# A change to a kernel

A Trainium2 kernel in Tile for eight cores. Each change is traced through the code before it is run; then its result is given, and at the end why.

## The inputs

From the reference program:

~~~python
kernel_name = 'mk_decoder_preln_d1_seqx_r4_aaf2dd'
~~~

The reference program's inputs, by name, type and shape, before any split over the cores:

~~~text
x: bfloat16 [4, 512, 512]
ctx_2048: bfloat16 [4, 512, 512]
L0_attn_W_qkv: bfloat16 [512, 1536]
L0_attn_W_out: bfloat16 [512, 512]
L0_attn_b_out: bfloat16 [512]
L0_xattn_Wq: bfloat16 [512, 512]
L0_xattn_Wk: bfloat16 [512, 512]
L0_xattn_Wv: bfloat16 [512, 512]
L0_ffn_router_weight: bfloat16 [512, 64]
L0_ffn_gate_proj: bfloat16 [64, 512, 192]
L0_ffn_up_proj: bfloat16 [64, 512, 192]
L0_ffn_down_proj: bfloat16 [64, 192, 512]
~~~

## The kernel

This version passes the check below.

~~~python
import numpy as np
import ml_dtypes
import concourse.bass as bass
import concourse.tile as tile
from concourse import mybir
F32 = mybir.dt.float32
F16 = mybir.dt.float16
BF = mybir.dt.bfloat16
I32 = mybir.dt.int32
ALU = mybir.AluOpType
AF = mybir.ActivationFunctionType
AX = mybir.AxisListType
ALLC = ("core_a", "core_b", "hbm")
NEG = -60000.0
def input_shard_spec():
    return {
        "x": (("core_a", "core_b"), None, None),
        "ctx_2048": (("core_a", "core_b"), None, None),
        "L0_ffn_gate_proj": (ALLC, None, None),
        "L0_ffn_up_proj": (ALLC, None, None),
        "L0_ffn_down_proj": (ALLC, None, None),
    }
def _consts():
    p = np.arange(128)
    inv = 1.0 / 10000.0 ** (np.arange(0, 32, 2, dtype=np.float64) / 32)
    ang = np.repeat(np.arange(512)[None, :] * inv[:, None], 2, axis=0)
    cos = np.tile(np.cos(ang), (4, 1))
    sin = np.tile(np.sin(ang), (4, 1))
    own = p[:, None] >= p[None, :]
    prev = p[None, :] >= p[:, None]
    full = np.where(np.concatenate([prev, own], 1), 0.0, NEG)
    first = np.where(np.concatenate([np.zeros_like(prev), own], 1), 0.0, NEG)
    half = np.zeros((2, 128, 1024), np.float16)
    for h in range(2):
        pos = np.concatenate([np.arange(128, 256), np.arange(h * 256, h * 256 + 256)])
        half[h, :, 0:384] = cos[:, pos]
        half[h, :, 384:768] = sin[:, pos]
        half[h, :, 768:1024] = full if h else first
    rot = np.zeros((128, 128))
    ev = np.arange(0, 128, 2)
    rot[ev + 1, ev] = -1.0
    rot[ev, ev + 1] = 1.0
    strict = (p[:, None] < p[None, :]) * 1.0
    iota = np.tile(np.arange(16.0)[None], (128, 1))
    c16 = np.concatenate([np.eye(128), rot, full, strict, np.ones((128, 128)), iota, (p[None, :] % 16 == p[:, None]) * 1.0], 1).astype(np.float16)
    msk = (np.arange(8)[None, :] == (p[:, None] // 16)) * 1.0
    par = np.stack([((p // 16) % 2 == k) * 1.0 for k in range(2)], 1)
    tokv = (np.arange(16)[None, :] * 128 + p[:, None]) - 2047.0
    dummy = 2048.0 + np.arange(2)[None, :] * 128 + p[:, None]
    eps = np.tile(np.array([[1e-5, 1e-6]]), (128, 1))
    c32 = np.concatenate([msk, par, tokv, dummy, eps], 1).astype(np.float32)
    return half, c16, c32, np.eye(128).astype(ml_dtypes.bfloat16)
def kernel(tc: tile.TileContext, ins: dict, outs: list) -> None:
    nc = tc.nc
    groups = [list(range(8))]
    half_np, c16_np, c32_np, ib_np = _consts()
    half_d = nc.inline_tensor(half_np, name="k_half")
    c16_d = nc.inline_tensor(c16_np, name="k_c16")
    c32_d = nc.inline_tensor(c32_np, name="k_c32")
    ib_d = nc.inline_tensor(ib_np, name="k_ib")
    XA = nc.dram_tensor("xa_all", [2048, 512], F16)
    OB = nc.dram_tensor("ob_all", [2048, 512], BF)
    PC = nc.dram_tensor("pc_part", [2304, 512], BF)
    x_d, ctx_d = ins["x"], ins["ctx_2048"]
    pid = nc.sync.partition_id()
    half = nc.sync.snap(pid % 2)
    with (
        tc.sbuf_pool(name="const", bufs=1) as C,
        tc.sbuf_pool(name="work", bufs=2) as W,
        tc.sbuf_pool(name="exps", bufs=4) as X,
        tc.sbuf_pool(name="gath", bufs=2) as GP,
        tc.psum_pool(name="psc", bufs=2) as PS,
        tc.psum_pool(name="pmm", bufs=2) as PM,
        tc.psum_pool(name="pav", bufs=2) as PA,
    ):
        nc.scalar.preload_act_table_set("natural_log_exp_and_others")
        xs = C.tile([128, 3, 512], BF, name="xs")
        nc.sync.dma_start(out=xs[:, 1:3, :], in_=x_d[0, bass.ds(half * 256, 256), :].rearrange("(t p) d -> p t d", p=128))
        nc.sync.dma_start(out=xs[:, 0, :], in_=x_d[0, 128:256, :])
        c32 = C.tile([128, c32_np.shape[1]], F32, name="c32")
        nc.scalar.dma_start(out=c32[:], in_=c32_d[:, :])
        c16 = C.tile([128, c16_np.shape[1]], F16, name="c16")
        nc.scalar.dma_start(out=c16[:], in_=c16_d[:, :])
        ib = C.tile([128, 128], BF, name="ib")
        nc.scalar.dma_start(out=ib[:], in_=ib_d[:, :])
        wqkv = C.tile([128, 4, 1536], BF, name="slot_wqkv")
        wq_src = ins["L0_attn_W_qkv"][:, :].rearrange("(k p) f -> p k f", p=128)
        hc_t = C.tile([128, 1024], F16, name="hc_t")
        raw = C.tile([128, 4, 4, 512], BF, name="slot_raw")
        ctx = raw[:, 3]
        wraw = {"Wk": raw[:, 0], "Wv": raw[:, 1], "Wq": raw[:, 2]}
        def load_raw(nm):
            nc.scalar.dma_start(out=wraw[nm], in_=ins["L0_xattn_" + nm][:, :].rearrange("(t p) d -> p t d", p=128))
        nc.sync.dma_start(out=wqkv[:, :, 0:384], in_=wq_src[:, :, 0:384])
        nc.sync.dma_start(out=hc_t[:], in_=half_d[bass.ds(half, 1), :, :].rearrange("o p f -> (o p) f"))
        nc.scalar.dma_start(out=ctx, in_=ctx_d[0, :, :].rearrange("(t p) d -> p t d", p=128))
        nc.sync.dma_start(out=wqkv[:, :, 384:768], in_=wq_src[:, :, 384:768])
        load_raw("Wk")
        nc.sync.dma_start(out=wqkv[:, :, 768:1152], in_=wq_src[:, :, 768:1152])
        nc.sync.dma_start(out=wqkv[:, :, 1152:1536], in_=wq_src[:, :, 1152:1536])
        load_raw("Wv")
        load_raw("Wq")
        bout = C.tile([128, 512], BF, name="bout")
        nc.scalar.dma_start(out=bout[:], in_=ins["L0_attn_b_out"][:].partition_broadcast(128))
        wout = C.tile([128, 4, 512], BF, name="wout")
        nc.sync.dma_start(out=wout[:], in_=ins["L0_attn_W_out"][:, :].rearrange("(t p) d -> p t d", p=128))
        wr = C.tile([128, 4, 64], BF, name="wr")
        nc.sync.dma_start(out=wr[:], in_=ins["L0_ffn_router_weight"][:, :].rearrange("(t p) d -> p t d", p=128))
        wg = C.tile([128, 8, 4, 192], BF, name="wg")
        for e in range(8):
            nc.sync.dma_start(out=wg[:, e], in_=ins["L0_ffn_gate_proj"][e].rearrange("(p k) i -> p k i", k=4))
        zt = C.tile([128, 512], BF, name="zt")
        nc.gpsimd.memset(zt[:], 0.0)
        nc.gpsimd.tensor_tensor(zt[:, 0:8], zt[:, 0:8], zt[:, 8:16], ALU.add)
        nc.sync.dma_start(out=PC[:, :].rearrange("(a p) d -> p a d", p=128), in_=zt[:].unsqueeze(1).to_broadcast([128, 18, 512]))
        idf = c16[:, 0:128]
        rotm = c16[:, 128:256]
        mask1 = c16[:, 256:512]
        strict = c16[:, 512:640]
        ones = c16[:, 640:768]
        iota = c16[:, 768:784]
        rep16 = c16[0:16, 784:912]
        msk8 = c32[:, 0:8]
        parm = c32[:, 8:10]
        tokv = c32[:, 10:26]
        dummy = c32[:, 26:28]
        eps5 = c32[:, 28:29]
        eps6 = c32[:, 29:30]
        cosT = hc_t[:, 0:384]
        sinT = hc_t[:, 384:768]
        mask0 = hc_t[:, 768:1024]
        def rsqrt(dst, src, scale, eps):
            nc.scalar.activation(dst, src, AF.Ln, bias=eps, scale=scale)
            nc.scalar.activation(dst, dst, AF.Exp, scale=-0.5)
        def layernorm(dst, src):
            st = W.tile([128, 6], F32, name="ln_st")
            mv = W.tile([128, 2], F32, name="ln_mv")
            rs = W.tile([128, 1], F32, name="ln_rs")
            nc.vector.bn_stats(st[:], src)
            nc.vector.bn_aggr(mv[:], st[:])
            rsqrt(rs[:], mv[:, 1:2], 1.0, eps5)
            nc.vector.tensor_scalar(dst, src, mv[:, 0:1], rs[:], ALU.subtract, ALU.mult)
        xnT = C.tile([128, 4, 384], F16, name="xnT")
        for t in (1, 2, 0):
            xn = W.tile([128, 512], F16, name="xn")
            layernorm(xn[:], xs[:, t, :])
            pt = PM.tile([128, 4, 128], F16, name="mm")
            for k in range(4):
                nc.tensor.transpose(pt[:, k, :], xn[:, k * 128:(k + 1) * 128], idf)
            nc.vector.tensor_copy(xnT[:, :, t * 128:(t + 1) * 128], pt[:])
        xres = C.tile([128, 2, 512], F32, name="xres")
        for t in range(2):
            nc.gpsimd.tensor_tensor(xres[:, t, :], xs[:, 1 + t, :], bout[:], ALU.add)
        wv3 = wqkv[:].rearrange("p k (f c) -> p k f c", c=3)
        qT = C.tile([128, 4, 256], F16, name="qT")
        kT = C.tile([128, 4, 384], F16, name="kT")
        def qkv_units():
            for hc in range(4):
                for c, n0, dst in ((0, 128, qT), (1, 0, kT)):
                    n = 384 - n0
                    pq = PM.tile([128, n], F32, name="mm")
                    for k in range(4):
                        nc.tensor.matmul(pq[:], lhsT=wv3[:, k, hc * 128:(hc + 1) * 128, c], rhs=xnT[:, k, n0:384], start=(k == 0), stop=(k == 3))
                    qs = W.tile([128, n], F16, name="rp_s%d" % c)
                    nc.scalar.copy(qs[:], pq[:])
                    pr = PA.tile([128, n], F32, name="av")
                    nc.tensor.matmul(pr[:], lhsT=rotm, rhs=qs[:], start=True, stop=True)
                    t1 = W.tile([128, n], F16, name="rp_1%d" % c)
                    t2 = W.tile([128, n], F16, name="rp_2%d" % c)
                    nc.gpsimd.tensor_tensor(t1[:], qs[:], cosT[:, n0:384], ALU.mult)
                    nc.vector.tensor_tensor(t2[:], pr[:], sinT[:, n0:384], ALU.mult)
                    nc.vector.tensor_tensor(dst[:, hc, :], t1[:], t2[:], ALU.add)
                    yield
            for t in range(3):
                pv = PM.tile([128, 512], F32, name="mm")
                for k in range(4):
                    nc.tensor.matmul(pv[:], lhsT=xnT[:, k, t * 128:(t + 1) * 128], rhs=wv3[:, k, :, 2], start=(k == 0), stop=(k == 3))
                nc.scalar.copy(vS[:, t, :, 0:32], pv[:].rearrange("p (h d) -> p h d", d=32))
                yield
        vS = C.tile([128, 3, 16, 33], F16, name="vS")
        nc.gpsimd.memset(vS[:, :, :, 32:33], 1.0)
        def load_wu():
            wu = C.tile([128, 8, 4, 192], BF, name="slot_wqkv")
            for e in range(8):
                nc.sync.dma_start(out=wu[:, e], in_=ins["L0_ffn_up_proj"][e].rearrange("(p k) i -> p k i", k=4))
            return wu
        wT = C.tile([128, 4, 4, 512], BF, name="slot_wT")
        def transposed(src, idx):
            dst = wT[:, idx]
            for i2 in range(2):
                pt = PS.tile([128, 2, 4, 128], BF, name="sc")
                for ii in range(2):
                    for o in range(4):
                        i = i2 * 2 + ii
                        nc.tensor.transpose(pt[:, ii, o, :], src[:, o, i * 128:(i + 1) * 128], ib[:])
                (nc.scalar.copy if i2 else nc.vector.tensor_copy)(dst[:, i2 * 2:i2 * 2 + 2, :], pt[:].rearrange("p a o f -> p a (o f)"))
                yield
        def self_attention(qb, x1):
            mask = mask1 if qb else mask0
            o = W.tile([128, 512], F16, name="sa_o")
            for hp in range(2):
                av = PA.tile([128, 8, 33], F32, name="av")
                for gp in range(2):
                    sc = PS.tile([128, 2, 2, 256], F32, name="sc")
                    for gi in range(2):
                        nc.tensor.matmul(sc[:, gi], lhsT=idf, rhs=mask.unsqueeze(1).to_broadcast([128, 2, 256]), start=True, stop=False)
                    for gi in range(2):
                        g = gp * 2 + gi
                        for hi in range(2):
                            hc = hp * 2 + hi
                            nc.tensor.matmul(sc[:, gi, hi, :], lhsT=qT[32 * g:32 * g + 32, hc, qb * 128:qb * 128 + 128], rhs=kT[32 * g:32 * g + 32, hc, qb * 128:qb * 128 + 256], start=False, stop=(hi == 1))
                    nm = W.tile([128, 4], F32, name="sa_nm")
                    scv = sc[:].rearrange("p g h k -> p (g h) k")
                    nc.vector.tensor_reduce(nm[:], scv, axis=AX.X, op=ALU.max)
                    scale = 1.0 / np.sqrt(32.0)
                    nc.vector.tensor_scalar(nm[:], nm[:], -scale, None, ALU.mult)
                    pe = W.tile([128, 4, 256], F16, name="sa_p")
                    for j in range(4):
                        nc.scalar.activation(pe[:, j, :], scv[:, j, :], AF.Exp, bias=nm[:, j:j + 1], scale=scale)
                    pt = PM.tile([128, 8, 128], F16, name="mm")
                    for j in range(8):
                        nc.tensor.transpose(pt[:, j, :], pe[:, j // 2, (j % 2) * 128:(j % 2) * 128 + 128], idf)
                    pT = W.tile([128, 8, 128], F16, name="sa_pT")
                    nc.vector.tensor_copy(pT[:], pt[:])
                    for gi in range(2):
                        for hi in range(2):
                            hh = hi * 4 + gp * 2 + gi
                            head = hp * 8 + hh
                            for b in range(2):
                                nc.tensor.matmul(av[:, hh, :], lhsT=pT[:, (gi * 2 + hi) * 2 + b, :], rhs=vS[:, qb + b, head, :], start=(b == 0), stop=(b == 1))
                    yield
                rc = W.tile([128, 8, 1], F32, name="sa_rc")
                nc.vector.reciprocal(rc[:], av[:, :, 32:33])
                nc.vector.tensor_tensor(o[:, hp * 256:hp * 256 + 256].rearrange("p (h d) -> p h d", d=32), av[:, :, 0:32], rc[:].to_broadcast([128, 8, 32]), ALU.mult)
            pt = PM.tile([128, 4, 128], F16, name="mm")
            for k in range(4):
                nc.tensor.transpose(pt[:, k, :], o[:, k * 128:(k + 1) * 128], idf)
            oT = W.tile([128, 4, 128], F16, name="sa_oT")
            nc.vector.tensor_copy(oT[:], pt[:])
            pp = PM.tile([128, 512], F32, name="mm")
            for k in range(4):
                nc.tensor.matmul(pp[:], lhsT=oT[:, k, :], rhs=wout[:, k, :], start=(k == 0), stop=(k == 3))
            nc.vector.tensor_tensor(x1, pp[:], xres[:, qb, :], ALU.add)
            yield
        def xq(qb, x1, qx):
            xn = W.tile([128, 512], F16, name="xn")
            layernorm(xn[:], x1)
            pt = PM.tile([128, 4, 128], F16, name="mm")
            for k in range(4):
                nc.tensor.transpose(pt[:, k, :], xn[:, k * 128:(k + 1) * 128], idf)
            xT = W.tile([128, 4, 128], F16, name="x2T")
            nc.vector.tensor_copy(xT[:], pt[:])
            yield
            pq = PM.tile([128, 512], F32, name="mm")
            for k in range(4):
                nc.tensor.matmul(pq[:], lhsT=xT[:, k, :], rhs=wqT[:, k, :], start=(k == 0), stop=(k == 3))
            yield
            sq = W.tile([128, 512], F32, name="xq_sq")
            nc.scalar.activation(sq[:], pq[:], AF.Square)
            ss = W.tile([128, 32], F32, name="xq_ss")
            nc.vector.tensor_reduce(ss[:], sq[:].rearrange("p (h d) -> p h d", d=16), axis=AX.X, op=ALU.add)
            rsqrt(ss[:], ss[:], 1.0 / 16, eps6)
            qh = W.tile([128, 512], F16, name="xq_h")
            nc.vector.tensor_tensor(qh[:].rearrange("p (h d) -> p h d", d=16), pq[:].rearrange("p (h d) -> p h d", d=16), ss[:].unsqueeze(2).to_broadcast([128, 32, 16]), ALU.mult)
            pt = PM.tile([128, 4, 128], F16, name="mm")
            for k in range(4):
                nc.tensor.transpose(pt[:, k, :], qh[:, k * 128:(k + 1) * 128], idf)
            for par in range(2):
                nc.vector.tensor_scalar(qx[:, :, par, :], pt[:], parm[:, par:par + 1], None, ALU.mult)
            yield
        kx = C.tile([128, 4, 512], F16, name="kx")
        vx = C.tile([128, 4, 32, 17], F16, name="vx")
        nc.gpsimd.memset(vx[:, :, :, 16:17], 1.0)
        ctxT = wT[:, 0]
        wkvT = [wT[:, 1], wT[:, 2]]
        wqT = wT[:, 3]
        def ctx_units():
            yield from transposed(ctx, 0)
            yield from transposed(wraw["Wk"], 1)
            yield from transposed(wraw["Wv"], 2)
            for t in range(4):
                yield from ctx_tile(t)
            yield from transposed(wraw["Wq"], 3)
        def ctx_tile(t):
            kh = W.tile([128, 512], F16, name="kh")
            for r in range(2):
                pk = PS.tile([128, 512], F32, name="sc")
                for k in range(4):
                    nc.tensor.matmul(pk[:], lhsT=ctxT[:, k, t * 128:(t + 1) * 128], rhs=wkvT[r][:, k, :], start=(k == 0), stop=(k == 3))
                pkv = pk[:].rearrange("p (h d c) -> p h d c", d=16, c=2)
                sq = W.tile([128, 16, 16], F32, name="kx_sq")
                nc.scalar.activation(sq[:], pkv[:, :, :, 0], AF.Square)
                ss = W.tile([128, 16], F32, name="kx_ss")
                nc.vector.tensor_reduce(ss[:], sq[:], axis=AX.X, op=ALU.add)
                rsqrt(ss[:], ss[:], 1.0 / 16, eps6)
                nc.vector.tensor_tensor(kh[:, r * 256:r * 256 + 256].rearrange("p (h d) -> p h d", d=16), pkv[:, :, :, 0], ss[:].unsqueeze(2).to_broadcast([128, 16, 16]), ALU.mult)
                nc.scalar.copy(vx[:, t, r * 16:r * 16 + 16, 0:16], pkv[:, :, :, 1])
                yield
            pt = PS.tile([128, 4, 128], F16, name="sc")
            for k in range(4):
                nc.tensor.transpose(pt[:, k, :], kh[:, k * 128:(k + 1) * 128], idf)
            nc.vector.tensor_copy(kx[:, :, t * 128:(t + 1) * 128], pt[:])
            yield
        def xattention(qb, qx, x1, x2):
            for f in range(4):
                av = PA.tile([128, 8, 17], F32, name="av")
                for gp in range(2):
                    ex = []
                    for cp in range(2):
                        sc = PS.tile([128, 2, 2, 256], F32, name="sc")
                        for gi in range(2):
                            g = gp * 2 + gi
                            for ci in range(2):
                                c = cp * 2 + ci
                                nc.tensor.matmul(sc[:, gi, ci, :], lhsT=kx[32 * g:32 * g + 32, f, c * 128:c * 128 + 128], rhs=qx[32 * g:32 * g + 32, f, :, :], start=True, stop=True)
                        e = X.tile([128, 2, 2, 2, 128], F16, name="ex")
                        nc.scalar.activation(e[:].rearrange("p a b c q -> p (a b c q)"), sc[:].rearrange("p a b q -> p (a b q)"), AF.Exp, scale=0.25)
                        ex.append(e)
                        yield
                    for gi in range(2):
                        for par in range(2):
                            hh = (gp * 2 + gi) * 2 + par
                            for c in range(4):
                                nc.tensor.matmul(av[:, hh, :], lhsT=ex[c // 2][:, gi, c % 2, par, :], rhs=vx[:, c, f * 8 + hh, :], start=(c == 0), stop=(c == 3))
                rc = W.tile([128, 8, 1], F32, name="xa_rc")
                nc.vector.reciprocal(rc[:], av[:, :, 16:17])
                t = W.tile([128, 8, 16], F32, name="xa_t")
                nc.vector.tensor_tensor(t[:], av[:, :, 0:16], rc[:].to_broadcast([128, 8, 16]), ALU.mult)
                nc.gpsimd.tensor_tensor(x2[:, f * 128:(f + 1) * 128], x1[:, f * 128:(f + 1) * 128], t[:].rearrange("p h d -> p (h d)"), ALU.add)
                yield
        def route(qb, xn3):
            pt = PM.tile([128, 4, 128], F16, name="mm")
            for k in range(4):
                nc.tensor.transpose(pt[:, k, :], xn3[:, k * 128:(k + 1) * 128], idf)
            xT = W.tile([128, 4, 128], F16, name="x2T")
            nc.vector.tensor_copy(xT[:], pt[:])
            pl = PM.tile([128, 64], F32, name="mm")
            for k in range(4):
                nc.tensor.matmul(pl[:], lhsT=xT[:, k, :], rhs=wr[:, k, :], start=(k == 0), stop=(k == 3))
            lg = W.tile([128, 64], F32, name="r_lg")
            nc.vector.tensor_copy(lg[:], pl[:])
            m8 = W.tile([128, 8], F32, name="r_m8")
            nc.vector.max(m8[:], lg[:])
            n0 = W.tile([128, 1], F32, name="r_n0")
            nc.vector.tensor_scalar(n0[:], m8[:, 0:1], -1.0, None, ALU.mult)
            e8 = W.tile([128, 8], F32, name="r_e8")
            s8 = W.tile([128, 1], F32, name="r_s8")
            nc.scalar.activation(e8[:], m8[:], AF.Exp, bias=n0[:], accum_out=s8[:])
            ea = W.tile([128, 64], F32, name="r_ea")
            nc.scalar.activation(ea[:], lg[:], AF.Exp, bias=n0[:])
            lr = W.tile([128, 64], F32, name="r_lr")
            nc.vector.match_replace(lr[:], m8[:], lg[:], -3.0e38)
            sel = W.tile([128, 64], F32, name="r_sel")
            nc.vector.tensor_tensor(sel[:], lr[:], lg[:], ALU.not_equal)
            rs = W.tile([128, 1], F32, name="r_rs")
            nc.vector.reciprocal(rs[:], s8[:])
            nc.vector.tensor_scalar(ea[:], ea[:], rs[:], 1e-30, ALU.mult, ALU.max)
            gt = C.tile([128, 64], F32, name="r_g%d" % qb)
            nc.vector.tensor_tensor(gt[:], ea[:], sel[:], ALU.mult)
            return gt
        GA = C.tile([128, 8, 2, 8], F32, name="GA")
        AA = C.tile([128, 8, 2, 512], BF, name="AA")
        XAv = XA[:, :].rearrange("(r b p) d -> r b p d", r=8, b=2)
        with tc.collective(replica_groups=groups, shared_outs=[GA[:], AA[:], OB[:], XA[:, :]], sems=6) as cc:
            s_x0, s_x1, s_g0, s_g1, s_a, s_o = cc.sems
            x1s = [xres[:, b, :] for b in range(2)]
            x2s = x1s
            incs = [None, None]
            qxs = [C.tile([128, 4, 2, 128], F16, name="qx%d" % b) for b in range(2)]
            def head(qb):
                yield from self_attention(qb, x1s[qb])
                yield from xq(qb, x1s[qb], qxs[qb])
            def tail(qb):
                xn3 = C.tile([128, 512], F16, name="xn3_%d" % qb)
                layernorm(xn3[:], x2s[qb])
                ix = cc.remote_dma_broadcast_einops(XAv[:, qb], xn3[:], remote_sem=(s_x0, s_x1)[qb], repeat="R p f -> S R p f")
                yield
                gt = route(qb, xn3)
                ig = cc.remote_dma_broadcast_einops(GA[:, :, qb, :], gt[:].rearrange("p (s e) -> p s e", s=8), remote_sem=(s_g0, s_g1)[qb], rearrange="R p S e -> S p R e")
                incs[qb] = (ix, ig)
                yield
            def run(*streams):
                live = list(streams)
                while live:
                    for st, n in list(live):
                        for _ in range(n):
                            if next(st, StopIteration) is StopIteration:
                                live.remove((st, n))
                                break
            run((qkv_units(), 1), (ctx_units(), 1))
            wu = load_wu()
            h1 = head(1)
            def first(it, n):
                for _ in range(n):
                    next(it)
                    yield
            run((head(0), 1))
            run((xattention(0, qxs[0], x1s[0], x2s[0]), 2), (h1, 1))
            run((xattention(1, qxs[1], x1s[1], x2s[1]), 2), (tail(0), 1))
            run((tail(1), 1))
            for qb in range(2):
                cc.wait_inc((s_g0, s_g1)[qb], incs[qb][1], acquire=[GA[:]])
                cc.wait_inc((s_x0, s_x1)[qb], incs[qb][0], acquire=[XA[:, :]])
            wd = C.tile([96, 8, 2, 512], BF, name="slot_wT")
            for e in range(8):
                nc.sync.dma_start(out=wd[:, e], in_=ins["L0_ffn_down_proj"][e].rearrange("(c p) d -> p c d", p=96))
            gav = GA[:].rearrange("p r b e -> p (r b) e")
            sel = C.tile([128, 16, 8], F16, name="sel")
            nc.vector.tensor_scalar(sel[:], gav, 0.0, None, ALU.is_gt)
            wgt = C.tile([128, 16, 8], F16, name="wgt")
            nc.gpsimd.tensor_copy(wgt[:], gav)
            tkv = C.tile([128, 16, 8], F16, name="tkv")
            nc.gpsimd.tensor_tensor(tkv[:], sel[:], tokv.unsqueeze(2).to_broadcast([128, 16, 8]), ALU.mult)
            pp = PM.tile([128, 16, 8], F32, name="mm")
            nc.tensor.matmul(pp[:], lhsT=strict, rhs=sel[:], start=True, stop=False)
            for j in range(15):
                n = 15 - j
                nc.tensor.matmul(pp[:, j + 1:16, :], lhsT=ones, rhs=sel[:, j:j + 1, :].to_broadcast([128, n, 8]), start=False, stop=(j == 14))
            pi = C.tile([128, 128], I32, name="pi")
            nc.vector.tensor_copy(pi[:], pp[:].rearrange("p j e -> p (j e)"))
            hii = C.tile([128, 128], I32, name="hii")
            nc.vector.tensor_scalar(hii[:], pi[:], 4, None, ALU.logical_shift_right)
            loi = C.tile([128, 128], I32, name="loi")
            nc.vector.tensor_scalar(loi[:], pi[:], 15, None, ALU.bitwise_and)
            hif = C.tile([128, 128], F16, name="hif")
            nc.vector.tensor_copy(hif[:], hii[:])
            lof = C.tile([128, 128], F16, name="lof")
            nc.vector.tensor_copy(lof[:], loi[:])
            iob = iota.unsqueeze(1).to_broadcast([128, 128, 16])
            oh = C.tile([128, 4, 128, 16], F16, name="slot_raw")
            ohl = oh[:, 0]
            nc.vector.tensor_tensor(ohl, lof[:].unsqueeze(2).to_broadcast([128, 128, 16]), iob, ALU.is_equal)
            ohh = oh[:, 1]
            nc.vector.tensor_tensor(ohh, hif[:].unsqueeze(2).to_broadcast([128, 128, 16]), iob, ALU.is_equal)
            rr = oh[:, 2:4]
            nc.vector.tensor_tensor(rr[:, 0], ohh, tkv[:].rearrange("p j e -> p (j e)").unsqueeze(2).to_broadcast([128, 128, 16]), ALU.mult)
            nc.vector.tensor_tensor(rr[:, 1], ohh, wgt[:].rearrange("p j e -> p (j e)").unsqueeze(2).to_broadcast([128, 128, 16]), ALU.mult)
            pt16 = PM.tile([16, 8, 2, 16], F32, name="mm")
            for e in range(8):
                for j in range(16):
                    nc.tensor.matmul(pt16[:, e], lhsT=ohl[:, j * 8 + e, :], rhs=rr[:, :, j * 8 + e, :], start=(j == 0), stop=(j == 15))
            t16 = C.tile([16, 256], F16, name="t16")
            nc.vector.tensor_copy(t16[:], pt16[:].rearrange("p e t h -> p (e t h)"))
            pw = PM.tile([128, 8, 2, 16], F32, name="mm")
            nc.tensor.matmul(pw[:].rearrange("p e t h -> p (e t h)"), lhsT=rep16, rhs=t16[:], start=True, stop=True)
            tw = C.tile([128, 32, 8], F32, name="tw")
            nc.vector.tensor_tensor(tw[:], pw[:].rearrange("p e t (h a) -> p (e t h) a", a=8), msk8.unsqueeze(1).to_broadcast([128, 32, 8]), ALU.mult)
            slots = C.tile([128, 8, 2, 2], F32, name="slots")
            nc.vector.tensor_reduce(slots[:].rearrange("p e t h -> p (e t h)"), tw[:], axis=AX.X, op=ALU.add)
            gidx = C.tile([128, 8, 2], I32, name="gidx")
            tokf = C.tile([128, 8, 2], F32, name="tokf")
            nc.vector.tensor_scalar(tokf[:], slots[:, :, 0, :], 2047.0, None, ALU.add)
            nc.vector.tensor_copy(gidx[:], tokf[:])
            val = C.tile([128, 8, 2], F32, name="val")
            nc.vector.tensor_scalar(val[:], slots[:, :, 1, :], 0.0, None, ALU.is_gt)
            dm = dummy.unsqueeze(1).to_broadcast([128, 8, 2])
            nc.vector.tensor_tensor(tokf[:], tokf[:], dm, ALU.subtract)
            nc.vector.tensor_tensor(tokf[:], tokf[:], val[:], ALU.mult)
            sidx = C.tile([128, 8, 2], I32, name="sidx")
            nc.vector.tensor_tensor(sidx[:], tokf[:], dm, ALU.add)
            def gather(e):
                xe = GP.tile([128, 2, 512], F16, name="xe")
                for h in range(2):
                    nc.gpsimd.indirect_dma_start(out=xe[:, h, :], out_offset=None, in_=XA[:, :], in_offset=bass.IndirectOffsetOnAxis(ap=gidx[:, e, h:h + 1], axis=0))
                return xe
            prev = []
            for e in range(8):
                xe = gather(e)
                pt = PM.tile([128, 4, 2, 128], F16, name="mm")
                for h in range(2):
                    xv = xe[:, h, :].rearrange("p (d k) -> p k d", k=4)
                    for k in range(4):
                        nc.tensor.transpose(pt[:, k, h, :], xv[:, k, :], idf)
                xeT = GP.tile([128, 4, 256], F16, name="xeT")
                nc.vector.tensor_copy(xeT[:], pt[:].rearrange("p k h s -> p k (h s)"))
                gu = PS.tile([128, 2, 2, 256], F32, name="sc")
                for w, ws in ((0, wg), (1, wu)):
                    for c in range(2):
                        for k in range(4):
                            nc.tensor.matmul(gu[0:96, w, c, :], lhsT=ws[:, e, k, c * 96:(c + 1) * 96], rhs=xeT[:, k, :], start=(k == 0), stop=(k == 3))
                sg = GP.tile([96, 2, 256], F32, name="sg")
                nc.scalar.activation(sg[:], gu[0:96, 0], AF.Silu)
                hT = GP.tile([96, 2, 256], BF, name="hT")
                nc.vector.tensor_tensor(hT[:], sg[:], gu[0:96, 1], ALU.mult)
                cur = []
                for h in range(2):
                    py = PA.tile([128, 512], F32, name="av")
                    for c in range(2):
                        nc.tensor.matmul(py[:], lhsT=hT[:, c, h * 128:(h + 1) * 128], rhs=wd[:, e, c, :], start=(c == 0), stop=(c == 1))
                    yt = GP.tile([128, 512], BF, name="yt%d" % h)
                    if h == 0:
                        nc.scalar.mul(yt[:], py[:], slots[:, e, 1, h:h + 1])
                    else:
                        nc.vector.tensor_scalar(yt[:], py[:], slots[:, e, 1, h:h + 1], None, ALU.mult)
                    i = nc.gpsimd.indirect_dma_start(out=PC[:, :], out_offset=bass.IndirectOffsetOnAxis(ap=sidx[:, e, h:h + 1], axis=0), in_=yt[:], in_offset=None, compute_op=ALU.add)
                    if cur:
                        tc.declare_no_dep(i.ins, cur[0].ins, reason="slots of one expert are distinct tokens")
                    cur.append(i)
            ia = cc.remote_dma_broadcast_einops(AA[:], PC[0:2048, :].rearrange("(s b p) d -> s p b d", s=8, b=2), remote_sem=s_a, rearrange="R S p b d -> S p R b d")
            cc.wait_inc(s_a, ia, acquire=[AA[:]])
            fin = C.tile([128, 2, 512], BF, name="fin")
            for b in range(2):
                pf = PM.tile([128, 512], F32, name="mm")
                for r in range(8):
                    nc.tensor.matmul(pf[:], lhsT=ib[:], rhs=AA[:, r, b, :], start=(r == 0), stop=(r == 7))
                nc.vector.tensor_tensor(fin[:, b, :], pf[:], x2s[b], ALU.add)
            io = cc.remote_dma_broadcast_einops(OB[:, :].rearrange("(r b p) d -> r p b d", r=8, b=2), fin[:], remote_sem=s_o, repeat="R p b d -> S R p b d")
            cc.wait_inc(s_o, io, acquire=[OB[:, :]])
        outv = outs[0][:, :, :].rearrange("n s d -> (n s) d")
        for q in range(4):
            nc.sync.dma_start(out=outv[q * 512:(q + 1) * 512], in_=OB[q * 512:(q + 1) * 512])
~~~

## The check

Each version is built for the chip and then run in the instruction-level simulator with its race detector on. The run must end, and the outputs must be finite and agree with the reference within bounds. A version can fail by a data race, a semaphore race, a deadlock, NaN or inf, wrong values, a read of memory that it has not written, or a refusal by the build. The simulator fills memory that was never written with NaN and refuses most reads of bytes that still belong to an earlier tile. Tile gives a tile its slot at its first write; tiles of one tag take their slots in the order in which the code first writes them, while other ready work may be reordered; a deadlock over slots is found when the kernel is built.

## Change 1, to the kernel above

~~~diff
--- before.py
+++ after.py
@@ -47,8 +47,7 @@
     par = np.stack([((p // 16) % 2 == k) * 1.0 for k in range(2)], 1)
     tokv = (np.arange(16)[None, :] * 128 + p[:, None]) - 2047.0
     dummy = 2048.0 + np.arange(2)[None, :] * 128 + p[:, None]
-    eps = np.tile(np.array([[1e-5, 1e-6]]), (128, 1))
-    c32 = np.concatenate([msk, par, tokv, dummy, eps], 1).astype(np.float32)
+    c32 = np.concatenate([msk, par, tokv, dummy], 1).astype(np.float32)
     return half, c16, c32, np.eye(128).astype(ml_dtypes.bfloat16)
 def kernel(tc: tile.TileContext, ins: dict, outs: list) -> None:
     nc = tc.nc
@@ -124,8 +123,11 @@
         parm = c32[:, 8:10]
         tokv = c32[:, 10:26]
         dummy = c32[:, 26:28]
-        eps5 = c32[:, 28:29]
-        eps6 = c32[:, 29:30]
+        epst = C.tile([128, 2], F32, name="epst")
+        nc.vector.memset(epst[:, 0:1], 1e-5)
+        nc.vector.memset(epst[:, 1:2], 1e-6)
+        eps5 = epst[:, 0:1]
+        eps6 = epst[:, 1:2]
         cosT = hc_t[:, 0:384]
         sinT = hc_t[:, 384:768]
         mask0 = hc_t[:, 768:1024]
@@ -198,36 +200,30 @@
         def self_attention(qb, x1):
             mask = mask1 if qb else mask0
             o = W.tile([128, 512], F16, name="sa_o")
+            scale = 1.0 / np.sqrt(32.0)
             for hp in range(2):
                 av = PA.tile([128, 8, 33], F32, name="av")
-                for gp in range(2):
-                    sc = PS.tile([128, 2, 2, 256], F32, name="sc")
-                    for gi in range(2):
-                        nc.tensor.matmul(sc[:, gi], lhsT=idf, rhs=mask.unsqueeze(1).to_broadcast([128, 2, 256]), start=True, stop=False)
-                    for gi in range(2):
-                        g = gp * 2 + gi
-                        for hi in range(2):
-                            hc = hp * 2 + hi
-                            nc.tensor.matmul(sc[:, gi, hi, :], lhsT=qT[32 * g:32 * g + 32, hc, qb * 128:qb * 128 + 128], rhs=kT[32 * g:32 * g + 32, hc, qb * 128:qb * 128 + 256], start=False, stop=(hi == 1))
-                    nm = W.tile([128, 4], F32, name="sa_nm")
-                    scv = sc[:].rearrange("p g h k -> p (g h) k")
-                    nc.vector.tensor_reduce(nm[:], scv, axis=AX.X, op=ALU.max)
-                    scale = 1.0 / np.sqrt(32.0)
-                    nc.vector.tensor_scalar(nm[:], nm[:], -scale, None, ALU.mult)
-                    pe = W.tile([128, 4, 256], F16, name="sa_p")
+                for g in range(4):
+                    sc = PM.tile([128, 2, 256], F32, name="mm")
+                    ms = W.tile([128, 2, 256], F32, name="sa_ms")
+                    nm = W.tile([128, 2], F32, name="sa_nm")
+                    pe = W.tile([128, 2, 256], F16, name="sa_p")
+                    for hi in range(2):
+                        hc = hp * 2 + hi
+                        nc.tensor.matmul(sc[:, hi, :], lhsT=qT[32 * g:32 * g + 32, hc, qb * 128:qb * 128 + 128], rhs=kT[32 * g:32 * g + 32, hc, qb * 128:qb * 128 + 256], start=True, stop=True)
+                    for hi in range(2):
+                        nc.vector.tensor_tensor_reduce(out=ms[:, hi, :], in0=sc[:, hi, :], in1=mask, scale=-scale, scalar=3.0e38, op0=ALU.add, op1=ALU.min, accum_out=nm[:, hi:hi + 1])
+                        nc.scalar.activation(pe[:, hi, :], ms[:, hi, :], AF.Exp, bias=nm[:, hi:hi + 1], scale=-1.0)
+                    yield
+                    pt = PM.tile([128, 4, 128], F16, name="mm")
                     for j in range(4):
-                        nc.scalar.activation(pe[:, j, :], scv[:, j, :], AF.Exp, bias=nm[:, j:j + 1], scale=scale)
-                    pt = PM.tile([128, 8, 128], F16, name="mm")
-                    for j in range(8):
                         nc.tensor.transpose(pt[:, j, :], pe[:, j // 2, (j % 2) * 128:(j % 2) * 128 + 128], idf)
-                    pT = W.tile([128, 8, 128], F16, name="sa_pT")
+                    pT = W.tile([128, 4, 128], F16, name="sa_pT")
                     nc.vector.tensor_copy(pT[:], pt[:])
-                    for gi in range(2):
-                        for hi in range(2):
-                            hh = hi * 4 + gp * 2 + gi
-                            head = hp * 8 + hh
-                            for b in range(2):
-                                nc.tensor.matmul(av[:, hh, :], lhsT=pT[:, (gi * 2 + hi) * 2 + b, :], rhs=vS[:, qb + b, head, :], start=(b == 0), stop=(b == 1))
+                    for hi in range(2):
+                        hh = hi * 4 + g
+                        for b in range(2):
+                            nc.tensor.matmul(av[:, hh, :], lhsT=pT[:, hi * 2 + b, :], rhs=vS[:, qb + b, hp * 8 + hh, :], start=(b == 0), stop=(b == 1))
                     yield
                 rc = W.tile([128, 8, 1], F32, name="sa_rc")
                 nc.vector.reciprocal(rc[:], av[:, :, 32:33])
@@ -283,19 +279,19 @@
             yield from transposed(wraw["Wq"], 3)
         def ctx_tile(t):
             kh = W.tile([128, 512], F16, name="kh")
+            pk = PS.tile([128, 2, 512], F32, name="sc")
             for r in range(2):
-                pk = PS.tile([128, 512], F32, name="sc")
                 for k in range(4):
-                    nc.tensor.matmul(pk[:], lhsT=ctxT[:, k, t * 128:(t + 1) * 128], rhs=wkvT[r][:, k, :], start=(k == 0), stop=(k == 3))
-                pkv = pk[:].rearrange("p (h d c) -> p h d c", d=16, c=2)
-                sq = W.tile([128, 16, 16], F32, name="kx_sq")
-                nc.scalar.activation(sq[:], pkv[:, :, :, 0], AF.Square)
-                ss = W.tile([128, 16], F32, name="kx_ss")
-                nc.vector.tensor_reduce(ss[:], sq[:], axis=AX.X, op=ALU.add)
-                rsqrt(ss[:], ss[:], 1.0 / 16, eps6)
-                nc.vector.tensor_tensor(kh[:, r * 256:r * 256 + 256].rearrange("p (h d) -> p h d", d=16), pkv[:, :, :, 0], ss[:].unsqueeze(2).to_broadcast([128, 16, 16]), ALU.mult)
-                nc.scalar.copy(vx[:, t, r * 16:r * 16 + 16, 0:16], pkv[:, :, :, 1])
-                yield
+                    nc.tensor.matmul(pk[:, r], lhsT=ctxT[:, k, t * 128:(t + 1) * 128], rhs=wkvT[r][:, k, :], start=(k == 0), stop=(k == 3))
+            pkv = pk[:].rearrange("p r (h d c) -> p (r h) d c", d=16, c=2)
+            sq = W.tile([128, 32, 16], F32, name="kx_sq")
+            nc.scalar.activation(sq[:], pkv[:, :, :, 0], AF.Square)
+            ss = W.tile([128, 32], F32, name="kx_ss")
+            nc.vector.tensor_reduce(ss[:], sq[:], axis=AX.X, op=ALU.add)
+            rsqrt(ss[:], ss[:], 1.0 / 16, eps6)
+            nc.vector.tensor_tensor(kh[:].rearrange("p (h d) -> p h d", d=16), pkv[:, :, :, 0], ss[:].unsqueeze(2).to_broadcast([128, 32, 16]), ALU.mult)
+            nc.scalar.copy(vx[:, t, :, 0:16], pkv[:, :, :, 1])
+            yield
             pt = PS.tile([128, 4, 128], F16, name="sc")
             for k in range(4):
                 nc.tensor.transpose(pt[:, k, :], kh[:, k * 128:(k + 1) * 128], idf)
@@ -387,15 +383,12 @@
                             if next(st, StopIteration) is StopIteration:
                                 live.remove((st, n))
                                 break
-            run((qkv_units(), 1), (ctx_units(), 1))
+            def lead():
+                yield from qkv_units()
+                yield from head(0)
+            run((lead(), 2), (ctx_units(), 1))
             wu = load_wu()
-            h1 = head(1)
-            def first(it, n):
-                for _ in range(n):
-                    next(it)
-                    yield
-            run((head(0), 1))
-            run((xattention(0, qxs[0], x1s[0], x2s[0]), 2), (h1, 1))
+            run((xattention(0, qxs[0], x1s[0], x2s[0]), 1), (head(1), 1))
             run((xattention(1, qxs[1], x1s[1], x2s[1]), 2), (tail(0), 1))
             run((tail(1), 1))
             for qb in range(2):
~~~

### Trace

1. The diff, in order.
   - `_consts`: `eps` leaves `c32`, which shrinks from 30 to 28 columns.
   - `epst` [128,2] F32 in pool C, two VectorE memsets; `eps5`/`eps6` point into it.
   - `self_attention`: loops over four `g` instead of two `gp`. `sc` moves from PS tag "sc" to PM tag "mm" as [128,2,256] F32; the mask is added by `tensor_tensor_reduce` into the new `ms`; `nm` is [128,2], `pe` [128,2,256], `pt` and `pT` [128,4,128]; two yields per `g`.
   - `ctx_tile`: one `pk` [128,2,512] F32 in tag "sc"; `kx_sq` and `kx_ss` double; one yield replaces the two inside the `r` loop.
   - Schedule: `lead()` = `qkv_units` then `head(0)`, run 2:1 with `ctx_units`; `xattention(0)` against `head(1)` at 1:1; `first` removed.

2. Constants. Columns: msk 8, par 2, tokv 16, dummy 2, which is 28. The remaining slices end at `c32[:, 26:28]`. The load uses `c32_np.shape[1]`, so it shrinks too. `epst` columns 0 and 1 are both memset before `layernorm` first uses `eps5`. All 128 partitions are covered and the values are unchanged. This hunk closes.

3. PSUM sizes. Tag "sc" stays at 4 KiB (2 banks) x 2 bufs = 4 banks; `pk` is 2*512*4 = 4096 bytes, the same. "mm" is 2 KiB x 2 = 2 banks; the new `sc` is 2*256*4 = 2048 bytes, one bank. "av" takes 2 banks. The total is 8 banks, as the Trainium skill's PSUM page gives. Each `pk[:, r]` is 512 fp32, exactly one bank. SBUF grows by `ms` (4 KiB over two bufs) and `kx_sq` (2 KiB), while `pe` and `pT` give back 2 KiB each; growth is small.

4. Does dropping the mask matmul break accumulation? Each score matmul is now `start=True, stop=True` over its own 256 columns. For hi=1 the start clears the bank's bits, but hi=0 has finished and only its data is read. The PSUM page says that bits are cleared, not data, so hi=0's scores survive.

5. Arithmetic of the reduce: `scale=-scale`, `op0=ALU.add`, `op1=ALU.min`, seed 3.0e38. Read as (in0 + in1)*scale with a running min, `ms` = -(s+mask)/sqrt(32) and `nm` = min = -max. The activation computes exp(-ms + nm) = exp(scaled score - max), the same softmax numerator. A masked column gives about +10607 in `ms`, so exp goes to 0. Only `sc` is in PSUM, `mask` and the outputs are in SBUF, so the one-PSUM-input limit on VectorE holds. Both mask halves are 256 wide, matching `sc[:, hi, :]`.

6. Head indexing. Old `hh = hi*4 + gp*2 + gi`, new `hh = hi*4 + g` with g = gp*2+gi: identical. `pT` index `hi*2 + b` matches transpose j, where `pe[:, j // 2]` is hi and j%2 is b. For g=3, hi=1: hh=7 and head hp*8+7. Correct.

7. `ctx_tile` shapes. `"p r (h d c) -> p (r h) d c"`: 512/32 = 16 h per r, so 32 heads; `kh` takes 32*16 = 512 columns and `vx[:, t, :, 0:16]` takes all 32. r=0 maps to heads 0-15 as before. Correct.

8. Slots under interleaving. `lead` uses "mm" and "av", `ctx_units` uses "sc" only. Within `lead`, `sc` then `pt` then the next `sc` rotate through two slots, each read before the next is needed. In the next run, `xattention(0)` and `head(1)` share "av": in code order the first writes are head hp0 (pass 2), x f0 (pass 3), x f1 (pass 8), head hp1 (pass 10), x f2 (pass 13), x f3 (pass 18), and each earlier tile's last read is traced before the slot is asked for again. No cycle appears.

9. Does everything `head(0)` reads exist by the time its lines are traced? Previously `run((qkv_units(), 1), (ctx_units(), 1))` finished before any head ran. Now both are in one run. `self_attention` needs `qT`, `kT`, `vS`, all traced in `qkv_units` ahead of it in the same generator. `xq` needs more: `rhs=wqT[:, k, :]`, where `wqT = wT[:, 3]` is written only by `yield from transposed(wraw["Wq"], 3)`, the last item of `ctx_units`. The two streams must therefore be counted.

10. Yields of `lead`.
    - `qkv_units`: 4*2 = 8 plus 3, so numbers 1 to 11.
    - `self_attention(0)`: 2 hp * 4 g * 2 = 16, plus the final one, so numbers 12 to 28.
    - `xq`: number 29 ends after the `xT` copy; number 30 issues the four `pq` matmuls on `wqT`; number 31 ends with `qx`.

11. Yields of `ctx_units`. Each `transposed` yields twice: ctx 1-2, Wk 3-4, Wv 5-6. Each `ctx_tile` now yields twice: 7-14 for four tiles. Wq: number 15 writes `dst[:, 0:2, :]`, number 16 writes `dst[:, 2:4, :]`.

12. The loop `for st, n in list(live): for _ in range(n): next(...)` takes `lead` first.
    - Pass 1: lead 1, 2, then ctx 1.
    - Pass 8: lead 15, 16, then ctx 8.
    - Pass 15: lead 29 and 30, then ctx 15.
    - Pass 16: lead 31 and the end of the generator, then ctx 16.

    The `pq` matmuls are thus traced in pass 15 before ctx 15 in the same pass and ctx 16 in the next. All four k slices of `wT[:, 3]` are unwritten in program order.

13. Can Tile's dependency tracking repair the order? It records accesses as they are traced: a read followed by a write is a write-after-read, so the Wq copies are made to wait for the matmuls. The reads come first on every schedule. Tag "slot_wT" has only `wT` at this point (`wd` comes much later), and only indices 0 to 2 of it are written, so the bytes of index 3 are fresh memory that no instruction has written.

14. `head(1)` in the next run reads `wqT` after ctx 16 and is sound; only query block 0 is hit.

15. Weighing. The arithmetic, banks and slots close. The schedule change makes `xq(0)` read `wT[:, 3]` before any write, by count and on every core. The expected first failure is a read of never-written memory; the NaN fill there would also spread through `pq` into block 0 if the read itself were let through, so NaN is the second candidate.

Verdict before the run: it reads memory that it has not written, or goes out of bounds (chance of passing: 3 in 100).

### Result

The version read memory that it had not written, or went out of bounds.

~~~text
concourse.bass_interp.WorkerFailure: Worker process crashed during simulation: 1 (exit code 1), 2 (exit code 1), 3 (exit code 1), 4 (exit code 1), 5 (exit code 1), 6 (exit code 1), 7 (exit code 1), 8 (exit code 1)
Worker 1 raised RuntimeError: Attempt to read data for sbuf tensor slot_wT_214 (id: 36) accessed memory that's uninitialized
(The other workers' errors are in this exception's `raised`, and on stderr.)
~~~

## Trying a fix

Step 12 already found this fault. The uninitialized tensor `slot_wT_214` in worker 1's message is `wT`, whose index 3 is `wqT`; the listing shows that all eight workers failed. The `transposed(wraw["Wq"], 3)` writes must be traced before lead 30.

~~~diff
--- before.py
+++ after.py
@@ -275,7 +275,7 @@
             yield from transposed(wraw["Wk"], 1)
             yield from transposed(wraw["Wv"], 2)
+            yield from transposed(wraw["Wq"], 3)
             for t in range(4):
                 yield from ctx_tile(t)
-            yield from transposed(wraw["Wq"], 3)
         def ctx_tile(t):
             kh = W.tile([128, 512], F16, name="kh")
~~~

The Wq copies become ctx 7 and 8 and are traced in passes 7 and 8, well before lead 30 in pass 15. The four context tiles become ctx 9 to 16 and still end before `xattention(0)` reads `kx` and `vx`. Tile sizes and totals stay the same. A remaining risk is a value error in `tensor_tensor_reduce`, which the first stop may have hidden; it looks sound. Chance of passing: 85 in 100.

The patched version passed the check.

The run confirms that tracing the Wq writes before `head(0)` reaches `xq` cures the fault in the simulator; the patched version was not run on a chip. It keeps the whole change, the 2:1 ratio included, and gives up only the Wq transposes' place after the four context tiles. The ratio in `run((lead(), 2), (ctx_units(), 1))` was another place: at 1:1, ctx 16 precedes lead 30 (not run). No run tested any other hunk alone.

## Why change 1 failed

Two things decide it: the generators and the ratio fix the traced order, and under Tile's dependency tracking a read traced before its writer only makes the writer wait. In the first kernel Wq stood last too, but `run((qkv_units(), 1), (ctx_units(), 1))` finished before any head started. A chip would be harmed: nothing in the program writes those bytes first, so block 0's cross-attention queries would be computed with whatever SBUF held as weights (not run).

The trace in hindsight. Steps 9 to 13 decided it, and their counts hold: 31 yields for `lead` and 16 for `ctx_units`. Step 8's claim about "av" holds with slots taken from a free pool: `xattention`'s second `av`, in pass 8, takes the slot freed in pass 5, while the head's first is read until pass 9. The patched version settles that doubt, and those on the reduce, the banks and `ctx_tile` in steps 3 to 8, for this check only; it keeps all of that code apart from the place of the Wq transposes.

To carry over. When generators that used to run one after another are interleaved, list every buffer the moved stream reads, find its writer in the other stream, and count yields at the given ratio to see which is traced first.
